# A change to a kernel

A Trainium2 kernel in raw Bass. Each change is traced through the code before it is run; then its result is given, and at the end why.

## The inputs

From the reference program:

~~~python
kernel_name = 'mk_macaron_d2_jaxref_r8_cb9c9f'
~~~

The reference program's inputs, by name, type and shape:

~~~text
L0_attn_hidden_states: float32 [1, 1024, 512]
L0_attn_in_proj_w: float32 [18560, 512]
L0_attn_conv_w: float32 [10240, 1, 4]
L0_attn_conv_b: float32 [10240]
L0_attn_dt_bias: float32 [128]
L0_attn_D: float32 [128]
L0_attn_norm_w: float32 [8192]
L0_attn_out_proj_w: float32 [512, 8192]
L0_ffn_kernel: bool [512, 512]
L0_ffn_scale: float32 []
L1_attn_Wq: float32 [512, 512]
L1_attn_Wk: float32 [128, 512]
L1_attn_Wv: float32 [128, 512]
L1_attn_Wo: float32 [512, 512]
L1_ffn_k0: bool [512, 512]
L1_ffn_s0: float32 []
L1_ffn_k1: bool [512, 512]
L1_ffn_s1: float32 []
L1_ffn_k2: bool [512, 512]
L1_ffn_s2: float32 []
~~~

## The kernel

This version passes the check below. Parts that the changes do not touch are left out, as marked.

~~~python
import math
from contextlib import ExitStack
import numpy as np
import concourse.bass as bass
from concourse import mybir
F32 = mybir.dt.float32
BF16 = mybir.dt.bfloat16
U8 = mybir.dt.uint8
I32 = mybir.dt.int32
ALU = mybir.AluOpType
ACT = mybir.ActivationFunctionType
AX = mybir.AxisListType
P = 128
S = 1024
D = 512
NT = S // P
KT = D // P
BANK = 512
# ... lines 19 to 35 left out
AD = 16
REP = AH // KVH
TOPK = 128
NEG = -3.0e38
# ... lines 40 to 73 left out
    sb = lambda n, s: ctx.enter_context(nc.sbuf_tensor(f"{name}_{n}", s, F32))
# ... lines 75 to 88 left out
def root(pool, env, L, t):
    pool.wait_ge(L.aggr_done, t + 1)
    pool.tensor_tensor(L.var_eps[:, t:t + 1], L.mean_var[:, t, 1:2], env.eps[:, 0:1], ALU.add).then_inc(L.var_done, 1)
# ... lines 92 to 109 left out
def front(nc, env, X, hT, masks, small):
    with ExitStack() as ctx:
        sb = lambda n, s, t: ctx.enter_context(nc.sbuf_tensor(f"f_{n}", s, t))
# ... lines 113 to 138 left out
        def _(dve):
# ... lines 140 to 159 left out
            for t in range(NT):
                dve.wait_ge(product_done, t + 1)
                dve.scalar_tensor_tensor(out=X[:, t, :], in0=product[t % 4][:], scalar=half_scale[:, 0:1],
                                         in1=X[:, t, :], op0=ALU.mult, op1=ALU.add).then_inc(added, 1)
# ... lines 164 to 228 left out
    sb = lambda n, s, t: ctx.enter_context(nc.sbuf_tensor(f"{name}_{n}", s, t))
# ... lines 230 to 254 left out
def mlp_weight(dve, env, M, i):
    n, k = i // KT, i % KT
    if n == 0:
        dve.tensor_scalar(M.weight[:, n, k, :], M.bits[:, n, k, :], 2.0, -1.0, ALU.mult, ALU.add).then_inc(M.weight_done, 1)
    else:
        dve.tensor_scalar(M.weight[:, n, k, :], M.bits[:, n, k, :], env.factor2[:, k:k + 1], env.minus_factor[:, k:k + 1],
                          ALU.mult, ALU.add).then_inc(M.weight_done, 1)
# ... lines 262 to 308 left out
def mlp_add(dve, M, X, product, t):
    dve.wait_ge(M.product_done, 16 + t + 1)
    dve.scalar_tensor_tensor(out=X[:, t, :], in0=product[t % 4][:], scalar=M.scale[:, 2:3],
                             in1=X[:, t, :], op0=ALU.mult, op1=ALU.add).then_inc(M.added, 1)
def middle(nc, env, X, hT):
    used, env.kept = env.kept, []
    with ExitStack() as ctx:
        sb = lambda n, s, t: ctx.enter_context(nc.sbuf_tensor(f"b_{n}", s, t))
# ... lines 317 to 340 left out
        def _(dve):
# ... lines 342 to 355 left out
            for t in range(NT):
                dve.wait_ge(product_done, t + 1)
                dve.scalar_tensor_tensor(out=X[:, t, :], in0=product[t % 4][:], scalar=half_scale[:, 0:1],
                                         in1=X[:, t, :], op0=ALU.mult, op1=ALU.add).then_inc(added, 1)
# ... lines 360 to 460 left out
def back(nc, env, X, hT, mixed, out):
    with ExitStack() as ctx:
        sb = lambda n, s, t=F32: ctx.enter_context(nc.sbuf_tensor(f"e_{n}", s, t))
# ... lines 464 to 554 left out
        def _(dve):
            for t in range(NT):
                dve.wait_ge(x_in[t], 16)
                dve.wait_ge(prod, t + 1)
                dve.tensor_tensor(X[:, t, :], product[t % 4][:], X[:, t, :], ALU.add).then_inc(added, 1)
# ... lines 560 to 581 left out
def mamba(nc, env, X, hT):
# ... lines 583 to 586 left out
    RING = 3
# ... lines 588 to 594 left out
    with ExitStack() as ctx:
        sb = lambda n, s, t=F32: ctx.enter_context(nc.sbuf_tensor(f"m_{n}", s, t))
# ... lines 597 to 604 left out
        w_proj = sb("w_proj", [P, RING, KT, 2 * P])
# ... lines 606 to 645 left out
        proj_w_in = [sem(f"proj_w_in{i}") for i in range(RING)]
# ... lines 647 to 698 left out
        def _(sp):
            sp.dma_start(dt_bias, env.dram["dt_bias"].partition_broadcast(P)).then_inc(dt_in, 16)
            for n in range(RING):
# ... lines 702 to 733 left out
        def _(pe):
            def strassen(g, p):
                n = g * NP + p
                a, b, c, d = banks[p % 2]
                w = w_proj[:, n % RING]
# ... lines 739 to 745 left out
                pe.wait_ge(proj_w_in[n % RING], 16 * (n // RING + 1))
# ... lines 747 to 894 left out
        def _(pool):
            def weight_sums(g, p):
                n = g * NP + p
                w, out = w_proj[:, n % RING], s_sums(p)
# ... lines 899 to 912 left out
                pool.wait_ge(proj_w_in[n % RING], 16 * (n // RING + 1))
                pool.tensor_tensor(out[:, 0], a_21, a_22, ALU.add).then_inc(s_done, 1)
# ... lines 915 to 920 left out
            for g in range(NG):
# ... lines 922 to 936 left out
                for u in range(NU):
# ... lines 938 to 953 left out
                    pool.tensor_tensor(square_two[:], squares[:, 0:2], squares[:, 2:4], ALU.add).then_inc(sq_step, 1)
# ... lines 955 to 957 left out
                    pool.tensor_tensor(square_sum[:, half], square_two[:, 0], square_two[:, 1], ALU.add).then_inc(sq_summed, 1)
                    if half:
                        pool.wait_ge(sq_summed, U + 1)
                        pool.wait_ge(ssq_prod, g * NT + c)
                        pool.tensor_tensor(square_all[:], square_sum[:, 0], square_sum[:, 1], ALU.add).then_inc(chunk_summed, 1)
# ... lines 963 to 965 left out
        def _(act):
# ... lines 967 to 1018 left out
            def next_load(n):
                if RING <= n < NG * NP:
                    act.dma_start(w_proj[:, n % RING], env.dram["w_proj"][n // NP, n % NP]).then_inc(proj_w_in[n % RING], 16)
# ... lines 1022 to 1048 left out
            for g in range(NG):
                for p in range(NP):
                    keep_p1(g, p)
                    next_load(g * NP + p + RING - 1)
# ... lines 1053 to 1097 left out
        def _(dve):
            def middle_sums(g, p):
# ... lines 1100 to 1103 left out
                dve.tensor_tensor(one_hi, b, two_lo, ALU.add).then_inc(u_done, 1)
                dve.wait_ge(prod_done, prod_at(g, p) + 3)
                dve.wait_ge(u_done, u_at(g, p) + 1)
                dve.tensor_tensor(two_hi, c, one_hi, ALU.add).then_inc(u_done, 1)
                dve.wait_ge(prod_done, prod_at(g, p) + 4)
                dve.wait_ge(u_done, u_at(g, p) + 2)
                dve.tensor_tensor(two_hi, d, two_hi, ALU.add).then_inc(c_done, 1)
            def last_sums(g, p):
# ... lines 1112 to 1114 left out
                dve.tensor_tensor(two_lo, c, one_hi, ALU.add).then_inc(c_done, 1)
                dve.wait_ge(prod_done, prod_at(g, p) + 7)
                dve.wait_ge(c_done, c_at(g, p) + 2)
                dve.tensor_tensor(one_hi, d, one_hi, ALU.add).then_inc(c_done, 1)
            def convolve(g, p, half):
# ... lines 1120 to 1123 left out
                for n in range(1, TAPS):
                    acc = xbc[:, j, n:S]
                    op = dve.scalar_tensor_tensor(out=acc, in0=src[:, 0:S - n],
                                                  scalar=conv_p[:, g, j, TAPS - 1 - n:TAPS - n], in1=acc,
                                                  op0=ALU.mult, op1=ALU.add)
# ... lines 1129 to 1147 left out
            def outputs(g, u):
# ... lines 1149 to 1161 left out
                for i in range(4):
                    dve.scalar_tensor_tensor(out=y[:, i, :], in0=xbc[:, half * 4 + i, c * P:(c + 1) * P],
                                             scalar=d_col[:, g, half * 4 + i:half * 4 + i + 1], in1=diag[:, i, :],
                                             op0=ALU.mult, op1=ALU.add).then_inc(y_step, 1)
                dve.wait_ge(y_step, at + 4)
                if c:
                    dve.tensor_tensor(y[:], faded[:], y[:], ALU.add).then_inc(y_summed, 1)
# ... lines 1169 to 1171 left out
                if c < NT - 1:
                    dve.wait_ge(state_prod, state_at(g, u))
                    if c:
                        dve.wait_ge(state_faded, faded_at(g, u))
                        dve.tensor_tensor(state[:, half], ps_state, state[:, half], ALU.add).then_inc(state_done, 1)
                    else:
                        dve.tensor_copy(state[:, half], ps_state).then_inc(state_done, 1)
            def mean_square(g, c):
                dve.wait_ge(ssq_prod, g * NT + c + 1)
                dve.tensor_scalar(ms[:, c:c + 1], ps_ssq, EPS, None, ALU.add).then_inc(ms_done, 1)
            def add_out(g, c):
                dve.wait_ge(out_prod, g * UG + 2 * c + 2)
                dve.wait_ge(rstd_done, g * NT + c + 1)
                dve.scalar_tensor_tensor(out=X[:, c, :], in0=ps_out[c % 2], scalar=rstd[:, c:c + 1],
                                         in1=X[:, c, :], op0=ALU.mult, op1=ALU.add).then_inc(added, 1)
            dve.tensor_tensor(t_3, b_22, t_1, ALU.subtract).then_inc(t_done, 1)
            dve.wait_ge(t_done, 1)
            dve.tensor_tensor(t_2, t_3, b_11, ALU.add).then_inc(t_done, 1)
# ... lines 1190 to 1194 left out
            dve.tensor_tensor(z, by_chunk(ps_d), over_tiles(dt_bias), ALU.add).then_inc(dt_step, 1)
            def shifted():
                dve.wait_ge(dt_acted, 2)
                dve.tensor_scalar(e, u_, 1.0, None, ALU.add).then_inc(dt_step, 1)
                dve.wait_ge(dt_step, 2)
                dve.tensor_scalar(r, e, -1.0, 1e-30, ALU.add, ALU.max).then_inc(dt_step, 1)
# ... lines 1201 to 1208 left out
            def finish_dt():
                dve.wait_ge(dt_step, 6)
                dve.scalar_tensor_tensor(out=r, in0=z, scalar=0.0, in1=ln, op0=ALU.max, op1=ALU.add).then_inc(dt_step, 1)
# ... lines 1212 to 1269 left out
def attention_inputs(nc, env, X, hT, qT, kT, v, q_tok, k_sums):
    HEADS = AH + KVH
    W = HEADS * AD
    GROUPS = HEADS // 8
    with ExitStack() as ctx:
        sb = lambda n, s, t=F32: ctx.enter_context(nc.sbuf_tensor(f"ai_{n}", s, t))
# ... lines 1276 to 1350 left out
        def rotate(engine, rope, heads, t):
# ... lines 1352 to 1357 left out
            engine.tensor_tensor(out, out, sine, ALU.add).then_inc(rope, 1)
            engine.wait_ge(rope, 4 * t + 4)
        def split(engine, split_done, heads, t, n):
            cols = slice(heads.start * AD, heads.stop * AD)
# ... lines 1362 to 1364 left out
            engine.tensor_copy(part[:, n, cols], src[:, cols]).then_inc(split_done, 1)
            engine.wait_ge(split_done, 5 * t + 2 * n + 1)
            if n < 2:
                engine.tensor_tensor(rest[:, n, cols], src[:, cols], part[:, n, cols], ALU.subtract).then_inc(split_done, 1)
# ... lines 1369 to 1411 left out
def attention_heads_general(nc, env, qT, kT, v, mixed):
    ROUNDS = TOPK // 8
    with ExitStack() as ctx:
        sb = lambda n, s, t=F32: ctx.enter_context(nc.sbuf_tensor(f"ag_{n}", s, t))
# ... lines 1416 to 1440 left out
        def _(pe):
            def scores(h, j, t):
                L = (t + 1) * P
                if t >= 2:
                    pe.wait_ge(e_done, h * NT + t - 1 + ONE)
                else:
                    pe.wait_ge(e_done, h * NT + ONE)
                for n in range(0, L, BANK):
                    w = min(BANK, L - n)
                    diagonal = n + w == L
                    if diagonal:
                        pe.matmul(ps_s[t % 2][:, L - P:L], env.ident_bf[:], env.future_bf[:], start=True, stop=False,
                                  skip_group_check=True)
                    last = pe.matmul(ps_s[t % 2][:, n:n + w], qT[:, h, t * P:(t + 1) * P], kT[:, j, n:n + w],
                                     start=not diagonal, stop=True, skip_group_check=True)
                last.then_inc(s_done, 1)
            with pe.If(pe.value_load(env.redo, min_val=0, max_val=1) > 0):
                with pe.Fori(0, KVH) as j:
                    with pe.Fori(0, REP) as i:
                        h = j * REP + i
                        scores(h, j, 0)
                        for t in range(NT):
                            if t < NT - 1:
                                scores(h, j, t + 1)
# ... lines 1465 to 1535 left out
                                          ALU.mult).then_inc(out_done, 1)
def check_extremes(nc, env, X, ps_x, used):
    with ExitStack() as ctx:
        sb = lambda n, s, t=F32: ctx.enter_context(nc.sbuf_tensor(f"ac_{n}", s, t))
        excess = sb("excess", [P, 3, NT - 1])
        row = sb("row", [P, 1])
        worst = sb("worst", [1, 1])
        ps_row = ps_x[0:1, 0:P]
        done = ctx.enter_context(nc.semaphore("ac_done"))
        turned = ctx.enter_context(nc.semaphore("ac_turned"))
        block = ctx.enter_context(nc.Block())
        @block.sync
        def _(sp):
            w_o, bits, raw_scale = env.back_tables
            w_in, bits_in, scale_in, x_in = env.back_in
            sp.dma_start(w_o, env.dram["wo"].rearrange("(k p) n -> p k n", p=P)).then_inc(w_in, 16)
            for t in range(NT):
                sp.dma_start(X[:, t, :], env.x_away[t * P:(t + 1) * P, :]).then_inc(x_in[t], 16)
            for n in range(3):
                sp.dma_start(bits[:, n], env.dram[f"k{n}"].rearrange("(k p) f -> p k f", p=P)).then_inc(bits_in, 16)
                sp.dma_start(raw_scale[:, n:n + 1], env.dram[f"s{n}"].partition_broadcast(P)).then_inc(scale_in, 16)
            clear_on(sp, used)
        @block.vector
        def _(dve):
            dve.tensor_scalar(excess[:, 0], env.most, -float(TOPK), None, ALU.add).then_inc(done, 1)
            dve.tensor_scalar(excess[:, 1], env.least, -1.0, TOPK - 8.0, ALU.mult, ALU.add).then_inc(done, 1)
            dve.wait_ge(done, 2)
            dve.tensor_tensor(excess[:, 2], excess[:, 0], excess[:, 1], ALU.max).then_inc(done, 1)
            dve.wait_ge(done, 3)
            dve.tensor_reduce(row[:], excess[:, 2], AX.X, ALU.max).then_inc(done, 1)
            dve.wait_ge(turned, 1)
            dve.tensor_reduce(worst[:], ps_row, AX.X, ALU.max).then_inc(done, 1)
            dve.wait_ge(done, 5)
            dve.tensor_scalar(env.redo, worst[:], 0.0, None, ALU.is_gt).then_inc(done, 1)
            dve.wait_ge(done, 6)
        @block.tensor
        def _(pe):
            pe.wait_ge(done, 4)
            pe.transpose(ps_row, row[:], env.ident[:]).then_inc(turned, 1)
def attention_heads_fast(nc, env, X, qT, kT, v, mixed, q_tok, k_sums):
    W = NT - 1
    OFF = [P * (t * (t + 1) // 2 - 1) for t in range(NT + 1)]
    FAR = 2.0 ** 20
    BIG = 1024.0
    RING = 3
    CHUNKS = [(t, b) for t in range(NT) for b in range(0, t + 1, 4)]
    NCH = len(CHUNKS)
    LAST_CHUNK = [max(i for i, (u, _) in enumerate(CHUNKS) if u == t) for t in range(NT)]
    CHUNK_AHEAD = (0,)
    CHUNKS_FIRST = (1,)
    CHUNKS_AFTER_MARKED = ((), (), (), (), (), (7,), (9,), ())
    CHUNKS_AFTER_SCORES = ((), (2,), (3, 4), (5,), (6,), (8,), (10,), (11,))
    LATER = 1
    SWEEPS = ((0, 0), (1, 2), (0, 1), (1, 3))
    FIRST, LAST = -1, AH + 3
    order = [(n - back, k) for n in range(AH + 1) for back, k in SWEEPS if 0 <= n - back < AH]
    MOVE_AT = {hk: i for i, hk in enumerate(order)}
    sign_share = np.cumsum([0] + [t + 1 for _ in SWEEPS for t in range(1, NT)])
    sign_share = sign_share / sign_share[-1]
    EXP_BEFORE = [[i for i in range(NCH) if lo <= (i + 0.3) / NCH < hi] for lo, hi in zip(sign_share[:-1], sign_share[1:])]
    ROWS_BEFORE = {14: 0, len(SWEEPS) * W: 1}
    with ExitStack() as ctx:
        sb = lambda n, s, t=F32: ctx.enter_context(nc.sbuf_tensor(f"ah_{n}", s, t))
        sems = []
        def sem(n):
            sems.append(ctx.enter_context(nc.semaphore(f"ah_{n}")))
            return sems[-1]
        z = sb("z", [P, RING, OFF[NT]])
        picked = env.picked
        table = sb("table", [P, 6, W])
        stats = sb("stats", [P, 2, 2, W])
        products = sb("products", [P, W, AD])
        guess = sb("guess", [P, 7, W])
        row_max = sb("row_max", [P, 4, NT])
        row_rest = sb("row_rest", [P, NT])
        rows = sb("rows", [P, S], BF16)
        trial = sb("trial", [P, RING, 2, W])
        bracket = sb("bracket", [P, RING, 2, 2, W])
        signs = sb("signs", [P, RING, W])
        side = sb("side", [P, 3, W])
        kept = sb("kept", [P, 2, 2, W])
        moved_in = sb("moved_in", [P, 2, 2, W])
        between = sb("between", [P, 2, W])
        slope = sb("slope", [P, 3, W])
        toward = sb("toward", [P, 2, W])
        missed = sb("missed", [P, 2, W])
        far = sb("far", [P, 2, W])
        cut = sb("cut", [P, 2, W])
        taken_count = sb("taken_count", [P, AH, W])
        top = sb("top", [P, 2, 8])
        surplus = sb("surplus", [P, 2, 8], I32)
        ranks = sb("ranks", [P, 8])
        taken8 = sb("taken8", [P, 8])
        inv = sb("inv", [P, NT])
        ident_taken = sb("ident_taken", [P, P], BF16)
        ident_back = sb("ident_back", [P, P], BF16)
        minus_rows = sb("minus_rows", [P, P], BF16)
        spare = X[:].rearrange("p t d -> p (t d)")
        eT = spare[:, 0:3 * BANK].rearrange("p (r c) -> p r c", r=3)
        mark = spare[:, 3 * BANK:5 * BANK].bitcast(BF16).rearrange("p (r c) -> p r c", r=2)
        sign = spare[:, 5 * BANK:7 * BANK].bitcast(BF16).rearrange("p (r c) -> p r c", r=2)
        parts = spare[:, 7 * BANK:8 * BANK].bitcast(BF16).rearrange("p (t q) -> p t q", t=NT)
        ps_z = ctx.enter_context(nc.psum_tensor("ah_ps_z", [P, S], F32))
        ps_m = ctx.enter_context(nc.psum_tensor("ah_ps_m", [P, S], F32))
        ps_e = [ctx.enter_context(nc.psum_tensor(f"ah_ps_e{i}", [P, 4, P], F32)) for i in range(2)]
        ps_o = ctx.enter_context(nc.psum_tensor("ah_ps_o", [P, NT, AD + 1], F32))
        ps_x = ctx.enter_context(nc.psum_tensor("ah_ps_x", [P, BANK], F32))
        ps_sample = ps_x[:, 0:W * (AD + 1)].rearrange("p (t d) -> p t d", t=W)
        table_in, set_up = sem("table_in"), sem("set_up")
        s_done, z_done, sampled, stats_done, guessed = (
            sem("s_done"), sem("z_done"), sem("sampled"), sem("stats_done"), sem("guessed"))
        counted, moved, cut_done, own = sem("counted"), sem("moved"), sem("cut_done"), sem("own")
        take_done, marked, pick_step, pick_done, least_done = (
            sem("take_done"), sem("marked"), sem("pick_step"), sem("pick_done"), sem("least_done"))
        split_done, row_done, rows_done = sem("split_done"), sem("row_done"), sem("rows_done")
        et_done, exp_done, av_done, inv_done, divided = (
            sem("et_done"), sem("exp_done"), sem("av_done"), sem("inv_done"), sem("divided"))
        SET_UP = 11
        program = ctx.enter_context(ExitStack())
        block = program.enter_context(nc.Block())
        cols = lambda t: slice(OFF[t], OFF[t + 1])
        live = lambda h: 0 <= h < AH
        z_at = lambda t: BANK * (t % 2) if t < 4 else 0
        m_at = lambda t: BANK * ((t + 1) % 2) if t < 4 else 0
        @block.sync
        def _(sp):
            sp.dma_start(table[:], env.dram["cut_table"]).then_inc(table_in, 16)
            sp.dma_start(ranks[:], env.dram["ranks8"].partition_broadcast(P)).then_inc(table_in, 16)
            sp.wait_ge(table_in, 32)
        @block.tensor
        def _(pe):
            def sample(h):
                if h >= 4:
                    pe.wait_ge(rows_done, 2 * (h - 3))
                if h >= 1:
                    pe.wait_ge(stats_done, 3 * h)
                for t in range(1, NT):
                    last = pe.matmul(ps_sample[:, t - 1, :], qT[:, h, t * P:(t + 1) * P], k_sums[:, h // REP, t, :],
                                     start=t == 1, stop=True, skip_group_check=True)
                last.then_inc(sampled, 1)
            def scores(h, t):
                L, at = (t + 1) * P, z_at(t)
                done = h * NT + t - (0 < t < 4)
                if done:
                    pe.wait_ge(z_done, done)
                for n in range(0, L, BANK):
                    w = min(BANK, L - n)
                    diagonal = n + w == L
                    if diagonal:
                        pe.matmul(ps_z[:, at + L - P:at + L], env.ident_bf[:], env.future_bf[:], start=True, stop=False,
                                  skip_group_check=True)
                    last = pe.matmul(ps_z[:, at + n:at + n + w], qT[:, h, t * P:(t + 1) * P], kT[:, h // REP, n:n + w],
                                     start=not diagonal, stop=True, skip_group_check=True)
                last.then_inc(s_done, 1)
            def marked_scores(h, t):
                L, at = (t + 1) * P, m_at(t)
                pe.wait_ge(take_done, h * W + t)
                done = h * W + t - 1 - (1 < t < 4)
                if done:
                    pe.wait_ge(pick_done, done)
                for n in range(0, L, BANK):
                    w = min(BANK, L - n)
                    diagonal = n + w == L
                    if diagonal:
                        pe.matmul(ps_m[:, at + L - P:at + L], env.ident_bf[:], env.future_bf[:], start=True, stop=False,
                                  skip_group_check=True)
                    pe.matmul(ps_m[:, at + n:at + n + w], qT[:, h, t * P:(t + 1) * P], kT[:, h // REP, n:n + w],
                              start=not diagonal, stop=False, skip_group_check=True)
                for n in range(0, L, BANK):
                    w = min(BANK, L - n)
                    last = pe.matmul(ps_m[:, at + n:at + n + w], ident_taken[:], mark[:, (h * W + t) % 2, n:n + w], start=False, stop=True,
                                     skip_group_check=True)
                last.then_inc(marked, 1)
            def turned_rows(h, half):
                pe.wait_ge(split_done, h + 1)
                if half == 0 and h + 3 < AH:
                    pe.wait_ge(stats_done, 3 * (h + 4))
                elif half or h:
                    pe.wait_ge(rows_done, 2 * h + half)
                for t in range(4):
                    last = pe.matmul(ps_x[:, t * P:(t + 1) * P], parts[:, 4 * half + t, :], env.ident_bf[:],
                                     start=t == 0, stop=True, skip_group_check=True)
                last.then_inc(row_done, 1)
            def exponents(h, i):
                t, b0 = CHUNKS[i]
                w = min(4, t + 1 - b0)
                g = h * NCH + i
                if g >= 2:
                    pe.wait_ge(exp_done, g - 1)
                pe.wait_ge(rows_done, 2 * h + 1 + t // 4)
                out = ps_e[g % 2]
                if t:
                    pe.wait_ge(pick_done, h * W + t)
                    for b in range(w):
                        at = OFF[t] + (b0 + b) * P
                        pe.matmul(out[:, b, :], picked[:, h % 2, at:at + P], ident_back[:], start=b == 0, stop=False,
                                  skip_group_check=True)
                pe.matmul(out[:, 0:w, :], minus_rows[:], rows[:, t * P:(t + 1) * P].unsqueeze(1).to_broadcast([P, w, P]),
                          start=t == 0, stop=False, skip_group_check=True)
                for b in range(w):
                    last = pe.matmul(out[:, b, :], kT[:, h // REP, (b0 + b) * P:(b0 + b + 1) * P], qT[:, h, t * P:(t + 1) * P],
                                     start=False, stop=True, skip_group_check=True)
                if b0 + w == t + 1:
                    last = pe.matmul(out[:, w - 1, :], env.future_bf[:], env.ident_bf[:], start=False, stop=True,
                                     skip_group_check=True)
                last.then_inc(et_done, 1)
            def add_v(g):
                h, i = divmod(g, NCH)
                t, b0 = CHUNKS[i]
                w = min(4, t + 1 - b0)
                pe.wait_ge(exp_done, g + 1)
                if i == 0 and h:
                    pe.wait_ge(divided, h)
                for b in range(w):
                    last = pe.matmul(ps_o[:, t, :], eT[:, g % 3, b * P:(b + 1) * P], v[:, b0 + b, h // REP, :],
                                     start=i == 0 and b == 0, stop=b0 + b == t, skip_group_check=True)
                last.then_inc(av_done, 1)
            def turn_and_add(h, chunks):
                for i in chunks:
                    exponents(h, i)
                    if h * NCH + i >= 2:
                        add_v(h * NCH + i - 2)
            pe.wait_ge(set_up, SET_UP)
            for n in range(FIRST, LAST):
                if live(n - 3):
                    turn_and_add(n - 3, CHUNK_AHEAD)
# ... lines 1762 to 1767 stand in the diff
                    if live(n - 2):
# ... lines 1769 to 1775 stand in the diff
                    if live(n - 3):
                        turn_and_add(n - 3, CHUNKS_AFTER_SCORES[t])
            add_v(AH * NCH - 2)
            add_v(AH * NCH - 1)
        @block.scalar
        def _(act):
            def count(h, k, t):
                if t == 1 and k == 0:
                    act.wait_ge(guessed, h + 1)
                elif t == 1:
                    act.wait_ge(moved, MOVE_AT[h, k - 1] + 1)
                if k == 0:
                    act.wait_ge(z_done, h * NT + t + 1)
                at = MOVE_AT[h, k] * W + t - 1
                if at >= 2:
                    act.wait_ge(counted, at - 1)
                act.activation(sign[:, at % 2, 0:(t + 1) * P], z[:, h % RING, cols(t)], ACT.Sign,
                               bias=trial[:, h % RING, 0, t - 1:t], scale=-1.0,
                               accum_out=signs[:, h % RING, t - 1:t]).then_inc(counted, 1)
            def exponential(g):
                t, b0 = CHUNKS[g % NCH]
                w = min(4, t + 1 - b0)
                act.wait_ge(et_done, g + 1)
                if g >= 3:
                    act.wait_ge(av_done, g - 2)
                act.activation(eT[:, g % 3, 0:w * P], ps_e[g % 2][:, 0:w, :].rearrange("p b q -> p (b q)"), ACT.Exp,
                               scale=0.25).then_inc(exp_done, 1)
            def row_out(h, half):
                act.wait_ge(row_done, 2 * h + half + 1)
                if h:
                    act.wait_ge(et_done, (h - 1) * NCH + LAST_CHUNK[3 if half == 0 else 7] + 1)
                act.activation(rows[:, half * BANK:(half + 1) * BANK], ps_x[:], ACT.Copy).then_inc(rows_done, 1)
            for n in range(FIRST, LAST):
                at = 0
                for back, k in SWEEPS:
                    for t in range(1, NT):
                        for i in EXP_BEFORE[at]:
                            g = (n - 3) * NCH + i - LATER
                            if 0 <= g < AH * NCH:
                                exponential(g)
                        if live(n - 2) and at in ROWS_BEFORE:
                            row_out(n - 2, ROWS_BEFORE[at])
                        if live(n - back):
                            count(n - back, k, t)
                        at += 1
                if live(n - 2):
                    row_out(n - 2, ROWS_BEFORE[at])
            for g in range(AH * NCH - LATER, AH * NCH):
                exponential(g)
        @block.gpsimd
        def _(pool):
            steps = [0]
            mean, mean_square, squared_mean, reach, variance, root, offset = (guess[:, i] for i in range(7))
            def first_cut(h):
                at, r = steps[0], h % RING
                pool.wait_ge(stats_done, 3 * h + 3)
                pool.tensor_tensor(mean, stats[:, h % 2, 0], table[:, 3], ALU.mult).then_inc(own, 1)
                pool.tensor_tensor(mean_square, stats[:, h % 2, 1], table[:, 3], ALU.mult).then_inc(own, 1)
                pool.tensor_copy(bracket[:, r, :, 1], far[:]).then_inc(own, 1)
                pool.wait_ge(own, at + 2)
                pool.tensor_tensor(squared_mean, mean, mean, ALU.mult).then_inc(own, 1)
                pool.wait_ge(own, at + 4)
                pool.tensor_tensor(variance, mean_square, squared_mean, ALU.subtract).then_inc(own, 1)
                pool.wait_ge(own, at + 5)
                pool.tensor_tensor(root, variance, env.half[:, 0:W], ALU.pow).then_inc(own, 1)
                pool.wait_ge(own, at + 6)
                pool.tensor_tensor(offset, root, table[:, 0], ALU.mult).then_inc(own, 1)
                pool.tensor_tensor(reach, root, table[:, 1], ALU.mult).then_inc(own, 1)
                pool.wait_ge(own, at + 7)
                pool.tensor_tensor(trial[:, r, 0], mean, offset, ALU.add).then_inc(guessed, 1)
                pool.wait_ge(own, at + 8)
                pool.wait_ge(guessed, h + 1)
                pool.tensor_tensor(bracket[:, r, 0, 0], trial[:, r, 0], reach, ALU.subtract).then_inc(own, 1)
                pool.tensor_tensor(bracket[:, r, 1, 0], trial[:, r, 0], reach, ALU.add).then_inc(own, 1)
                pool.wait_ge(own, at + 10)
                steps[0] = at + 10
            def move(h, k):
                at, r = steps[0], h % RING
                pool.wait_ge(counted, (MOVE_AT[h, k] + 1) * W)
                pool.tensor_tensor(trial[:, r, 1], signs[:, r], table[:, 2], ALU.subtract).then_inc(own, 1)
                pool.tensor_tensor(toward[:, 0], table[:, 4], signs[:, r], ALU.subtract).then_inc(own, 1)
                pool.wait_ge(own, at + 1)
                pool.tensor_scalar(side[:, 0], trial[:, r, 1], 0.0, None, ALU.is_lt).then_inc(own, 1)
                pool.tensor_scalar(side[:, 1], trial[:, r, 1], 0.0, None, ALU.is_ge).then_inc(own, 1)
                pool.tensor_scalar(side[:, 2], trial[:, r, 1], 0.0, None, ALU.is_lt).then_inc(own, 1)
# ... lines 1861 to 1866 left out
                pool.tensor_scalar(missed[:, 0], trial[:, r, 1], 2.0 * (TOPK - LEAST), None, ALU.is_gt).then_inc(own, 1)
                pool.wait_ge(own, at + 7)
                pool.tensor_tensor(bracket[:, r], kept[:], moved_in[:], ALU.add).then_inc(own, 1)
                pool.wait_ge(own, at + 8)
                pool.tensor_tensor(missed[:, 1], missed[:, 0], side[:, 0], ALU.add).then_inc(own, 1)
                pool.wait_ge(own, at + 9)
                pool.tensor_tensor(between[:], bracket[:, r, 1], bracket[:, r, 0], ALU.subtract).then_inc(own, 1)
                pool.wait_ge(own, at + 10)
                pool.tensor_tensor(toward[:, 1], toward[:, 0], missed[:, 1], ALU.mult).then_inc(own, 1)
                pool.wait_ge(own, at + 11)
                pool.tensor_tensor(slope[:, 0], between[:, 1], table[:, 5], ALU.pow).then_inc(own, 1)
                pool.wait_ge(own, at + 13)
                pool.tensor_tensor(slope[:, 1], between[:, 0], slope[:, 0], ALU.mult).then_inc(own, 1)
                pool.wait_ge(own, at + 14)
                pool.tensor_tensor(slope[:, 2], slope[:, 1], toward[:, 1], ALU.mult).then_inc(own, 1)
                pool.wait_ge(own, at + 15)
                steps[0] = at + 15
                if k < COUNTS - 1:
                    pool.tensor_tensor(trial[:, r, 0], trial[:, r, 0], slope[:, 2], ALU.add).then_inc(moved, 1)
                    pool.wait_ge(moved, MOVE_AT[h, k] + 1)
                else:
                    if h >= 2:
                        pool.wait_ge(take_done, (h - 1) * W)
                    pool.tensor_tensor(cut[:, h % 2], trial[:, r, 0], slope[:, 2], ALU.add).then_inc(cut_done, 1)
                    pool.sem_inc(moved, 1)
            def split_max(h):
                at = steps[0]
                pool.wait_ge(z_done, (h + 1) * NT)
                if h:
                    pool.wait_ge(row_done, 2 * h)
                pool.tensor_copy(parts[:, :, 0], row_max[:, h % 4]).then_inc(own, 1)
                pool.wait_ge(own, at + 1)
                pool.tensor_tensor(row_rest[:], row_max[:, h % 4], parts[:, :, 0], ALU.subtract).then_inc(own, 1)
                pool.wait_ge(own, at + 2)
                pool.tensor_copy(parts[:, :, 1], row_rest[:]).then_inc(own, 1)
                pool.wait_ge(own, at + 3)
                pool.tensor_tensor(parts[:, :, 2], row_rest[:], parts[:, :, 1], ALU.subtract).then_inc(split_done, 1)
                steps[0] = at + 3
            pool.wait_ge(table_in, 32)
            pool.wait_ge(set_up, SET_UP)
            for n in range(FIRST, LAST):
                if live(n - 2):
                    split_max(n - 2)
                if live(n + 1):
                    first_cut(n + 1)
                for back, k in SWEEPS:
                    if live(n - back):
                        move(n - back, k)
        @block.vector
        def _(dve):
            def sample(h):
                dve.wait_ge(sampled, h + 1)
                if h >= 2:
                    dve.wait_ge(guessed, h - 1)
                if h:
                    dve.wait_ge(stats_done, 3 * h)
                dve.tensor_copy(stats[:, h % 2, 0], ps_sample[:, :, AD]).then_inc(stats_done, 1)
                dve.tensor_tensor(products[:], ps_sample[:, :, 0:AD], q_tok[:, 1:NT, h, :], ALU.mult).then_inc(stats_done, 1)
            def add_sample(h):
                dve.wait_ge(stats_done, 3 * h + 2)
                dve.tensor_reduce(stats[:, h % 2, 1], products[:], AX.X, ALU.add).then_inc(stats_done, 1)
            def evacuate(h, t):
                dve.wait_ge(s_done, h * NT + t + 1)
                if t == 0:
                    if h >= 4:
                        dve.wait_ge(split_done, h - 3)
                    dve.tensor_reduce(row_max[:, h % 4, 0:1], ps_z[:, 0:P], AX.X, ALU.max).then_inc(z_done, 1)
                    return
                if h >= RING:
                    dve.wait_ge(take_done, (h - RING) * W + t)
                dve.tensor_scalar(z[:, h % RING, cols(t)], ps_z[:, z_at(t):z_at(t) + (t + 1) * P], 0.0, NEG, ALU.add, ALU.max,
                                  accum_out=row_max[:, h % 4, t:t + 1]).then_inc(z_done, 1)
            def take(h, t):
                if t == 1:
                    dve.wait_ge(cut_done, h + 1)
                if h * W + t > 2:
                    dve.wait_ge(marked, h * W + t - 2)
                dve.tensor_scalar(mark[:, (h * W + t) % 2, 0:(t + 1) * P], z[:, h % RING, cols(t)], cut[:, h % 2, t - 1:t], 0.0,
                                  ALU.is_ge, ALU.add, accum_out=taken_count[:, h, t - 1:t]).then_inc(take_done, 1)
            def excess(h, t):
                at = h * W + t - 1
                if at >= 2:
                    dve.wait_ge(pick_step, 3 * at - 3)
                dve.wait_ge(take_done, at + 1)
                dve.tensor_scalar(surplus[:, at % 2], ranks[:], taken_count[:, h, t - 1:t], float(TOPK), ALU.add,
                                  ALU.is_ge).then_inc(pick_step, 1)
            def pick(h, t):
                at = h * W + t - 1
                r = at % 2
                if at >= 2:
                    dve.wait_ge(pick_done, at - 1)
                if t == 1:
                    excess(h, t)
                dve.wait_ge(marked, at + 1)
                dve.max(top[:, r], ps_m[:, m_at(t):m_at(t) + (t + 1) * P]).then_inc(pick_step, 1)
                dve.wait_ge(pick_step, 3 * at + 2)
                dve.copy_predicated(top[:, r], surplus[:, r], taken8[:]).then_inc(pick_step, 1)
                if t < W:
                    excess(h, t + 1)
                if h >= 2:
                    dve.wait_ge(et_done, (h - 2) * NCH + LAST_CHUNK[t] + 1)
                dve.wait_ge(pick_step, 3 * at + 3)
                dve.match_replace(picked[:, h % 2, cols(t)], top[:, r], ps_m[:, m_at(t):m_at(t) + (t + 1) * P],
                                  TAKEN).then_inc(pick_done, 1)
            def divide(h):
                dve.wait_ge(av_done, (h + 1) * NCH)
                if h:
                    dve.wait_ge(divided, h)
                dve.reciprocal(inv[:], ps_o[:, :, AD]).then_inc(inv_done, 1)
                dve.wait_ge(inv_done, h + 1)
                dve.tensor_tensor(mixed[:, :, h, :], ps_o[:, :, 0:AD], inv[:].unsqueeze(2).to_broadcast([P, NT, AD]),
                                  ALU.mult).then_inc(divided, 1)
            dve.memset(taken8[:], TAKEN).then_inc(set_up, 1)
            dve.memset(env.half[:], 0.5).then_inc(set_up, 1)
            dve.memset(far[:, 0], -FAR).then_inc(set_up, 1)
            dve.memset(far[:, 1], FAR).then_inc(set_up, 1)
            dve.memset(parts, 0.0).then_inc(set_up, 1)
            dve.memset(minus_rows[:], 0.0).then_inc(set_up, 1)
            dve.tensor_scalar(ident_taken[:], env.ident_bf[:], TAKEN, None, ALU.mult).then_inc(set_up, 1)
            dve.tensor_scalar(ident_back[:], env.ident_bf[:], BIG / TAKEN, None, ALU.mult).then_inc(set_up, 1)
            dve.wait_ge(set_up, 8)
            dve.memset(parts[:, 1:NT, 3], 1.0).then_inc(set_up, 1)
            dve.memset(minus_rows[0:4, :], -BIG).then_inc(set_up, 1)
            dve.wait_ge(set_up, SET_UP - 1)
            dve.memset(minus_rows[0:3, :], -1.0).then_inc(set_up, 1)
            dve.wait_ge(table_in, 32)
            dve.wait_ge(set_up, SET_UP)
            for n in range(FIRST, LAST):
                if live(n + 1):
# ... lines 1996 to 2001 stand in the diff
                    take(n - 2, 1)
                    take(n - 2, 2)
# ... lines 2004 to 2010 stand in the diff
            divide(AH - 1)
            dve.wait_ge(take_done, AH * W)
            by_tile = taken_count[:].rearrange("p h w -> p w h")
            dve.tensor_reduce(env.least, by_tile, AX.X, ALU.min).then_inc(least_done, 1)
            dve.tensor_reduce(env.most, by_tile, AX.X, ALU.max).then_inc(least_done, 1)
            dve.wait_ge(least_done, 2)
        program.close()
        check_extremes(nc, env, X, ps_x, sems)
def build(nc, args, out):
    with ExitStack() as ctx:
        env = Record()
        env.dram = args
        env.kept = []
        env.x_away = nc.dram_tensor("x_away", (S, D), F32, kind="Internal").ap()
        env.cs_rows = nc.dram_tensor("cs_rows", (2 * NG * NT, HU * P), F32, kind="Internal").ap()
        env.fade_rows = nc.dram_tensor("fade_rows", (2 * NG * NT, HU * P), F32, kind="Internal").ap()
        sb = lambda n, s, t=F32: ctx.enter_context(nc.sbuf_tensor(n, s, t))
        X = sb("X", [P, NT, D])
        hT = sb("hT", [P, KT, S])
        masks = sb("masks", [P, 5, P])
        small = sb("small", [P, 5, 8])
        env.ident_bf = sb("ident_bf", [P, P], BF16)
        env.future_bf = sb("future_bf", [P, P], BF16)
        env.minus_rank = sb("minus_rank", [P, NH])
        env.ident, env.upto, env.after, env.ones = (masks[:, i] for i in range(4))
        env.factor, env.factor2, env.minus_factor = (small[:, i, 0:KT] for i in range(3))
        env.small_one = small[:, 0, 0:1]
        env.spare = masks[:, 4]
        env.half = sb("half", [P, 8])
        redo = sb("redo", [1, 1], I32)
        env.redo = redo[0:1, 0:1]
        extremes = sb("extremes", [P, 2, 8])
        env.spare8 = [extremes[:, i] for i in range(2)]
        env.least, env.most = (extremes[:, i, 0:NT - 1] for i in range(2))
        env.minus_half, env.eps = small[:, 3, :], small[:, 4, :]
        with nc.sbuf_tensor("m_xdt", [P, 2, 4, 2, HD], F32) as xdt:
            env.xdt = xdt
            env.dt_w = xdt[:].rearrange("p a b c d -> p (a b c d)")[:, 0:KT * NH].rearrange("p (k h) -> p k h", k=KT)
            front(nc, env, X, hT, masks, small)
            mamba(nc, env, X, hT)
        tables = sb("tables", [P, P * (NT * (NT + 1) // 2 - 1)])
        w_q, w_kv, cos, sin = (tables[:, lo:hi] for lo, hi in ((0, 2048), (2048, 3072), (3072, 3200), (3200, 3328)))
        env.qkv_tables = [w_q.rearrange("p (k n) -> p k n", k=KT), w_kv.rearrange("p (k n) -> p k n", k=KT),
                          cos.rearrange("p (t d) -> p t d", t=NT), sin.rearrange("p (t d) -> p t d", t=NT)]
        env.back_tables = [w_q.rearrange("p (k n) -> p k n", k=KT),
                           tables[:, 2048:3584].bitcast(U8).rearrange("p (n k f) -> p n k f", n=3, k=KT), tables[:, 3584:3587]]
        env.back_in = [ctx.enter_context(nc.semaphore(f"back_{n}")) for n in ("w_in", "bits_in", "scale_in")]
        env.back_in.append([ctx.enter_context(nc.semaphore(f"back_x_in{t}")) for t in range(NT)])
        env.picked = tables[:].bitcast(BF16).rearrange("p (n q) -> p n q", n=2)
        middle(nc, env, X, hT)
        mixed = attention(nc, env, X, hT)
        back(nc, env, X, hT, mixed, out)
def constants():
    k, m = np.arange(P)[:, None], np.arange(P)[None, :]
    masks = np.stack([k == m, k <= m, k > m, np.ones((P, P)), np.where(k < m, NEG, 0)], 1).astype(np.float32)
    row = np.arange(D).reshape(KT, P).T
    factor = np.where(row < NE, 1.0, INH).astype(np.float32)
    small = np.zeros((P, 5, 8), np.float32)
    small[:, 0, :KT], small[:, 1, :KT], small[:, 2, :KT], small[:, 3], small[:, 4] = (
        factor, 2 * factor, -factor, -0.5, EPS)
    n = (np.arange(NT - 1)[None, :] + 1) * P + np.arange(P)[:, None] + 1.0
    lo, hi = np.full(n.shape, -8.0), np.full(n.shape, 8.0)
    above = np.vectorize(lambda a: 0.5 * math.erfc(a / math.sqrt(2)))
    for _ in range(40):
# ... lines 2075 to 2084 left out
    sign = np.where(np.arange(AD) < AD // 2, -1, 1).astype(np.float32)
    return {"masks": masks, "small": small, "cos": np.cos(angle), "sin": np.sin(angle) * sign,
# ... lines 2087 to 2132 left out
~~~

## The check

Each version is built for the chip and then run in the instruction-level simulator with its race detector on. The run must end, and the outputs must be finite and agree with the reference within bounds. A version can fail by a data race, a semaphore race, a deadlock, NaN or inf, wrong values, a read of memory that it has not written, or a refusal by the build. The simulator fills memory that was never written with NaN and refuses most reads of bytes that still belong to an earlier tile. The race detector takes semaphore waits and drains, with what follows from them, as order. Queue order serves between TensorE's matmuls and transposes, except in the row-tile case below; on another engine it does not order a compute instruction's write after an earlier compute instruction's read, whatever the distance. It also counts as data races, when nothing orders them, two engines on one PSUM bank and 32-partition quadrant, reads included; two matmuls from different row tiles of one tiling mode into one bank and quadrant; and two Pool instructions in which different Q7 cores both read or both write the same 16 partitions, the cores being counted from each operand's start partition. A wait on an engine's compute instruction covers its earlier compute instructions. Most reads of SBUF or PSUM bytes last written under another tensor's name are refused, padding included.

## Change 1, to the kernel above

~~~diff
--- before.py
+++ after.py
@@ -1762,6 +1762,7 @@
                 if live(n + 1):
                     scores(n + 1, 0)
                     sample(n + 1)
+                    scores(n + 1, 1)
                 if live(n - 3):
                     turn_and_add(n - 3, CHUNKS_FIRST)
                 for t in range(1, NT):
@@ -1769,7 +1770,7 @@
                         marked_scores(n - 2, t)
                     if live(n - 3):
                         turn_and_add(n - 3, CHUNKS_AFTER_MARKED[t])
-                    if live(n + 1):
+                    if live(n + 1) and t > 1:
                         scores(n + 1, t)
                     if live(n - 2) and t in (2, 7):
                         turned_rows(n - 2, t // 7)
@@ -1996,6 +1997,7 @@
                     evacuate(n + 1, 0)
                     sample(n + 1)
                     add_sample(n + 1)
+                    evacuate(n + 1, 1)
                 if live(n - 4):
                     divide(n - 4)
                 if live(n - 2):
@@ -2004,7 +2006,7 @@
                 for t in range(1, NT):
                     if live(n - 2):
                         pick(n - 2, t)
-                    if live(n + 1):
+                    if live(n + 1) and t > 1:
                         evacuate(n + 1, t)
                     if live(n - 2) and t + 2 < NT:
                         take(n - 2, t + 2)
~~~

### Trace

1. Hunks in order.
 - PE, after `sample(n + 1)`: adds `scores(n + 1, 1)`. It writes `ps_z` bank 1 (`z_at(1)` = 512), waits on `z_done` and increments `s_done`.
 - PE, t loop: the guard becomes `live(n + 1) and t > 1`, so `scores(n + 1, 1)` is issued once, earlier than before.
 - DVE, after `add_sample(n + 1)`: adds `evacuate(n + 1, 1)`. It reads `ps_z` bank 1, writes `z[:, h % RING, cols(1)]` and `row_max[:, h % 4, 1:2]`, waits on `s_done` and `take_done`, and increments `z_done`.
 - DVE, t loop: the same guard, so tile 1 is evacuated once, ahead of `divide(n - 4)`, the takes and `pick(n - 2, 1)`.

2. PE hunks: are the counts still aligned? Per head, `s_done` still rises in tile order 0, 1, 2 .. 7. `scores(h, 1)` computes `done = h * NT + t - (0 < t < 4)` = 8h. For h = 0 that is 0 and there is no wait. For h = 1 it waits `z_done` >= 8, which covers the last tile of head 0, the previous user of bank 1. `scores(h, 2)` writes bank 0 after 8h + 1, meaning tile 0 has been evacuated. `scores(h, 3)` writes bank 1 after 8h + 2, meaning tile 1 has been evacuated. No PE write meets a DVE read in one bank, so the PE counts hold.

3. First trip, n = -1, h = 0. PE issues `scores(0, 0)`, `sample(0)`, `scores(0, 1)`. DVE runs `evacuate(0, 0)` on `s_done` >= 1, then `sample(0)`, `add_sample(0)`, and `evacuate(0, 1)` on `s_done` >= 2. The test `if h >= RING:` is false for h = 0. `z_done` reaches 2, then 8 after the t loop. No earlier instruction depends on a later one here.

4. n = 0 (h = 1) and n = 1 (h = 2). `live(n - 2)` is false for both, so there are no takes or picks, and h < 3 skips the `take_done` wait. Slots 1 and 2 of `z` are filled for the first time. DVE `sample(2)` waits `guessed` >= 1, which Pool supplies through `first_cut(0)` after `stats_done` 3. ACT `count(h, 0, 1)` waits `z_done` >= 8h + 2, still met by tile 1 because the evacuation order is unchanged. These trips close.

5. n = 2, h = 3: does the `z` ring still free in time? Is head 3 live? `w_q` has 2048 columns over KT = 4, which is 512 per k; at AD = 16 that makes AH = 32. So it is live. `evacuate(3, 1)` now takes the branch `if h >= RING:` and executes `dve.wait_ge(take_done, (h - RING) * W + t)` = 0 * 7 + 1 = 1. Slot 3 % 3 = 0 still holds head 0, and this wait protects it until `take(0, 1)` has read it.

6. Who raises `take_done` to 1? The only printed increment is in `take`: `ALU.is_ge, ALU.add, accum_out=taken_count[:, h, t - 1:t]).then_inc(take_done, 1)`, on DVE. `take(n - 2, 1)` with n = 2 is `take(0, 1)`, the first take of the program, because `live(n - 2)` was false at every earlier n. In the changed code it stands after `evacuate(n + 1, 1)` in the same DVE stream. `take_done` is therefore 0 when DVE reaches the wait, and the instruction that would raise it sits behind the wait. The Trainium skill's PSUM page describes the VectorE queue as strict FIFO, so `take(0, 1)` cannot pass it.

7. Could another engine release it? PE `marked_scores` and Pool `move` only wait on `take_done`. PE stops in `marked_scores(0, 1)`, which itself needs `take_done` >= 1. Pool and ACT then run out of inputs from DVE. Nothing breaks the cycle. The old position was safe: both `take(n - 2, 1)` and `take(n - 2, 2)` preceded the t loop, so `evacuate(n + 1, 1)` found its count already on the way. Tile 0 can stay ahead because `evacuate(h, 0)` returns before the ring wait.

8. Remaining places. `row_max[:, h % 4, 1:2]` for h >= 4 follows the `split_done` wait of `evacuate(h, 0)`, but that is never reached. The operands are the same as before the move, so no legality or space question arises.

9. Weighing: the trips n = -1, 0 and 1 show no race or bad read. At n = 2, DVE waits for its own later instruction on every schedule, whatever the data. The forecast is a hang at `evacuate(3, 1)`, with `take_done` at 0 against 1.

Verdict before the run: it deadlocks (chance of passing: 2 in 100).

### Result

The version deadlocked.

~~~text
DeadlockException: Deadlock detected!
simulate(): machine quiescent with 45 timeline(s) still parked — deadlock:
  core 0 I-19226: parked on SemWait { wait: SyncWait { sync_type: semaphore, id: 116, ant_name: Some("ah_take_done"), wait_mode: sem_ge_imm, wait_value: Some(1), wait_reg: None }, receive_overhead_ns: 29 }
  core 0 I-27780: parked on SemWait { wait: SyncWait { sync_type: semaphore, id: 110, ant_name: Some("ah_row_done"), wait_mode: sem_ge_imm, wait_value: Some(1), wait_reg: None }, receive_overhead_ns: 8 }
  core 0 I-31446: parked on SemWait { wait: SyncWait { sync_type: semaphore, id: 120, ant_name: Some("ah_counted"), wait_mode: sem_ge_imm, wait_value: Some(63), wait_reg: None }, receive_overhead_ns: 35 }
[cut]
~~~

## Trying a fix

Steps 5 and 6 found this fault: I-19226 waits `ah_take_done` >= 1 in `evacuate(3, 1)`, ahead of `take(0, 1)` on DVE. The early evacuation must follow that take; directly after both takes it still precedes `pick(n - 2, 1)`, and the PE hunks can stay.

~~~diff
--- before.py
+++ after.py
@@ -1998,5 +1998,4 @@
                     sample(n + 1)
                     add_sample(n + 1)
-                    evacuate(n + 1, 1)
                 if live(n - 4):
                     divide(n - 4)
@@ -2004,4 +2003,6 @@
                     take(n - 2, 1)
                     take(n - 2, 2)
+                if live(n + 1):
+                    evacuate(n + 1, 1)
                 for t in range(1, NT):
                     if live(n - 2):
~~~

For h = n + 1 the wait needs 7(h - 3) + 1, which `take(n - 2, 1)` now supplies earlier in the DVE stream. `scores(n + 1, 1)` needs only `z_done` 8h from the previous trip, so no new cycle appears. Tile order and every count stay the same, and `pick(n - 2, 1)` uses `ps_m`, not `ps_z`. The remaining risk is an order that the old `pick` before `evacuate` gave; no printed wait depends on it, so a pass is expected. Chance of passing: 93 in 100.

The patched version passed the check.

The pass confirms that evacuating tile 1 after both takes ends the deadlock; the patched version was not run on a chip. The patch cures the fault and keeps the early PE scores, but gives up evacuating ahead of `divide(n - 4)` and the takes. The try's "I-19226 waits `ah_take_done` >= 1 in `evacuate(3, 1)`" is likely wrong: the number is below those of ACT's and Pool's waits and the DVE block is written last, so it fits PE's `marked_scores(0, 1)`.

## Why change 1 failed

A wait in an in-order stream cannot be met by a later instruction of that stream. The rule comes from the code, with the Trainium skill's PSUM page, which calls the VectorE queue strict FIFO. Before the change, `take(n - 2, 1)` stood ahead of `evacuate(n + 1, 1)` in every trip that has both and so raised the count that the ring wait asks for.

A chip would hang too (not run): the skill's hang-debugging page lists unsatisfiable semaphore waits as a cause.

The trace in hindsight. The forecast was right, and steps 5 and 6 decided it. One side remark is false, in step 7: "Pool and ACT then run out of inputs from DVE". The message shows `ah_row_done` 1 and `ah_counted` 63. ACT lacks `turned_rows(0, 0)` from the PE, which stands behind the parked `marked_scores(0, 1)`, and Pool's `move(2, 1)` lacks (8 + 1) * 7 = 63 counts from ACT; of the three, PE alone is held directly by DVE. Step 5's AH = 32 is inferred from the `w_q` width, since its line is left out; the deadlock agrees that head 3 is live. The counts in steps 2 to 4 recount correctly.

To carry over. When a wait for a ring slot moves earlier in an engine's own stream, check at the first trip where the ring wraps that the releasing instruction on that same engine is still issued before the wait; otherwise place the wait behind the release or give the ring another slot.
